# A change to a kernel

A Trainium2 kernel in raw Bass. Each change is traced through the code before it is run; then its result is given, and at the end why.

## The inputs

The reference program's inputs, by name, type and shape:

~~~text
x: float32 [32, 112, 512]
ctx_2048: float32 [32, 375, 512]
mask_BxS2_ik0: int32 [32, 375]
L0_attn_qkv: float32 [512, 1536]
L0_attn_o_proj: float32 [512, 512]
L0_attn_gamma: float32 [512]
L0_attn_beta: float32 [512]
L0_xattn_Wq: float32 [512, 512]
L0_xattn_bq: float32 [512]
L0_xattn_Wk: float32 [512, 512]
L0_xattn_bk: float32 [512]
L0_xattn_Wv: float32 [512, 512]
L0_xattn_bv: float32 [512]
L0_xattn_Wo: float32 [512, 512]
L0_xattn_bo: float32 [512]
L0_xattn_ln_gamma: float32 [512]
L0_xattn_ln_beta: float32 [512]
L0_xattn_residual_scale: float32 []
L0_ffn_w1: float32 [2048, 512]
L0_ffn_b1: float32 [2048]
L0_ffn_w2: float32 [512, 2048]
L0_ffn_b2: float32 [512]
~~~

## The kernel

This version passes the check below. Parts that the changes do not touch are left out, as marked.

~~~python
from contextlib import ExitStack
import concourse.bass as bass
from concourse import mybir
F32 = mybir.dt.float32
F32R = mybir.dt.float32r
BF16 = mybir.dt.bfloat16
I32 = mybir.dt.int32
ALU = mybir.AluOpType
ACT = mybir.ActivationFunctionType
AX_X = mybir.AxisListType.X
RMAX = bass.bass_isa.ReduceOp.max
B, S, D = 32, 112, 512
T = 375
TP = 376
P = 128
C = D // P
GB = 4
NG = B // GB
GT = GB * S
HD = 32
NJ = P // HD
TC = 3
TW = T // TC
HID = 2048
M = HID // P
# ... lines 26 to 31 left out
XSCALE = float(HD) ** -0.5
ASCALE = float(D) ** -0.5
RES = 4
PASSES = ((0, 0), (0, 1), (1, 0))
def wait(eng, sem, value):
    if isinstance(value, int) and value <= 0:
        return
    eng.wait_ge(sem, value)
# ... lines 40 to 47 left out
def span(start, n):
    return slice(start, start + n) if isinstance(start, int) else bass.ds(start, n)
class Names:
    def __init__(self, nc, ctx, tag):
        self.nc, self.ctx, self.tag = nc, ctx, tag
    def sb(self, name, shape, dt=F32):
        return self.ctx.enter_context(self.nc.sbuf_tensor(f"{self.tag}_{name}", shape, dt))
    def banks(self, name, n, dt=F32, width=512):
        return [self.ctx.enter_context(self.nc.psum_tensor(f"{self.tag}_{name}{i}", [P, width], dt)) for i in range(n)]
    def sem(self, name):
        return self.ctx.enter_context(self.nc.semaphore(f"{self.tag}_{name}"))
def row(ap, n=S):
    return ap.rearrange("(a d) -> a d", a=1).broadcast_to([n, ap.shape[0]])
def self_attention(nc, x, wqT, wkT, wvT, wo, gamma, beta, xwq, xbq, w1, w2, xw, ctxT, wraw, wA, wZ, wQ, w1q, w2q, sw1, sw2, x1_d, q_d):
    with ExitStack() as ctx:
# ... lines 63 to 66 left out
        gam, bet, bq = n.sb("gam", [P, C]), n.sb("bet", [P, C]), n.sb("bq", [P, C])
# ... lines 68 to 73 left out
        xhat, z, res, x1 = n.sb("xhat", [S, GB, D]), raw[2][0:S], raw[3][0:S], qraw[0:S]
# ... lines 75 to 80 left out
        pr = n.sb("pr", [S, GB, S])
# ... lines 82 to 85 left out
        st, mv, ve, rstd = (n.sb("st", [S, GB, 6]), n.sb("mv", [S, GB, 2]), n.sb("ve", [S, GB]), n.sb("rstd", [S, GB]))
# ... lines 87 to 94 left out
        zero_ok, const_ok = n.sem("zero_ok"), n.sem("const_ok")
# ... lines 96 to 103 left out
        q_done, qhi_ok, qlo_ok, q_out = n.sem("q_done"), n.sem("qhi_ok"), n.sem("qlo_ok"), n.sem("q_out")
# ... lines 105 to 110 left out
        q_v = q_d.rearrange("t (g b) p c s -> t g p b (c s)", b=GB)
        q_b = [t[:].bitcast(F32).rearrange("p b c s -> p b (c s)") for t in q]
        x1_v = x1_d.rearrange("(g b) s d -> g s b d", b=GB)
        def first(g):
            return isinstance(g, int) and g == 0
        def last(g):
            return isinstance(g, int) and g == NG - 1
        @block.sync
        def _(sp):
            for h in range(2):
                for k, w in enumerate((wqT, wkT)):
                    sp.dma_start(raw[k][:, 2 * h:2 * h + 2, :], w[:, 2 * h:2 * h + 2, :]).then_inc(w_in[h], 16)
            for k, w in enumerate((wvT, wo)):
                sp.dma_start(raw[2 + k][:], w).then_inc(w_in[2 + k], 16)
            for t, v in ((gam, gamma), (bet, beta), (bq, xbq)):
# ... lines 126 to 130 left out
            def unit(par, pair):
                src = (w1.rearrange("p (u c) i -> u p c i", c=C) if par == 0 else w2.rearrange("p u (c i) -> u p c i", c=C))
                sp.dma_start(wraw[:], src[pair]).then_inc(u_in, 16)
            unit(0, 0)
            def body(g, par, pair):
# ... lines 136 to 139 left out
                if not last(g):
                    sp.wait_ge(u_int, g + 1)
                    unit(1 - par, pair + par)
# ... lines 143 to 146 left out
                if not first(g):
                    sp.wait_ge(x1_ok, 4 * g)
                    sp.dma_start(x1_v[g - 1], x1).then_inc(x1_out, 16)
                    sp.wait_ge(qlo_ok, 4 * g)
                    for k in range(2):
                        sp.dma_start(q_v[k, g - 1], q_b[k]).then_inc(q_out, 16)
            steps(sp, body, NG, 2)
            sp.wait_ge(xw_lo, 2)
            sp.dma_start(wraw[:, :, 0:TP], ctxT[0]).then_inc(ctx_in, 16)
            sp.wait_ge(xw_lo, 3)
            sp.dma_start(raw[0][:], xw[2]).then_inc(xw_in[2], 16)
            sp.wait_ge(x1_ok, 4 * NG)
            sp.dma_start(x1_v[NG - 1], x1).then_inc(x1_out, 16)
            for c in range(C):
                sp.wait_ge(qlo_ok, 4 * (NG - 1) + c + 1)
                for k in range(2):
                    sp.dma_start(q_v[k, NG - 1, :, :, c * S:(c + 1) * S], q_b[k][:, :, c * S:(c + 1) * S]).then_inc(q_out, 16)
            sp.wait_ge(x1_out, 16 * NG)
            sp.wait_ge(q_out, 32 * (NG - 1) + 32 * C)
            sp.wait_ge(ctx_in, 16)
        @block.gpsimd
        def _(pool):
            for t, value in ((ident, 0.0), (identb, 0.0), (causal, 0.0), (half, -0.5)):
                nc.gpsimd.memset(t[:], value).then_inc(zero_ok, 1)
            pool.wait_ge(zero_ok, 4)
            for t in (ident, identb):
                nc.gpsimd.affine_select(out=t[:], in_=t[:], compare_op=ALU.not_equal, fill=1.0, base=0,
                                        pattern=[[-1, P]], channel_multiplier=1).then_inc(const_ok, 1)
# ... lines 175 to 184 left out
            def body(i, par, pair):
# ... lines 186 to 190 left out
        def by_batch(bank):
            return bank[:, 0:GT].rearrange("p (b s) -> p b s", b=GB)
        @block.scalar
        def _(act):
            for k in range(8):
                act.wait_ge(prod_done, k + 1)
                w = wA if k < 4 else wZ
                nc.scalar.copy(w[0][:, k % 4, :], bM[k % 2][:, 0:D]).then_inc(prod_hi, 1)
            act.wait_ge(small_in, 48)
            def queries(g):
                for c in range(C):
                    act.wait_ge(q_done, 4 * g + c + 1)
                    if c == 0:
                        wait(act, q_out, 32 * g)
                    nc.scalar.activation(q[0][:, :, c, :], by_batch(bM[c % 2]), ACT.Identity, bias=bq[:, c:c + 1]).then_inc(qhi_ok, 1)
            def x1_high(g):
                for c in range(C):
# ... lines 208 to 210 left out
                    nc.scalar.copy(x1T[0][:, c, :], bX[c][:, 0:GT]).then_inc(x1hi_ok, 1)
            def unit(g, par, pair, f):
                act.wait_ge(u_turn, 4 * g + f + 1)
                if par == 0:
                    nc.scalar.copy(w1q[:, f, span(pair * D, D)], bW[:, 0:D]).then_inc(u_ok, 1)
                else:
                    nc.scalar.copy(w2q[:, C * f:C * f + C, span(pair * P, P)],
                                   bW[:, 0:D].rearrange("p (m o) -> p m o", m=C)).then_inc(u_ok, 1)
            def turned(g):
                for c in range(C):
# ... lines 221 to 224 left out
                    nc.scalar.activation(xnT[:, c, :], bX[c][:, 0:GT], ACT.Identity,
                                         bias=bet[:, c:c + 1], scale=gam[:, c:c + 1]).then_inc(xnT_ok, 1)
            def body(g, par, pair):
                for c in range(C):
                    act.wait_ge(g_done, 4 * g + c + 1)
                    nc.scalar.copy(gT[:, c, :], bM[c % 2][:, 0:GT]).then_inc(g_ok, 1)
                unit(g, par, pair, 0)
                if not first(g):
                    x1_high(g - 1)
                unit(g, par, pair, 1)
                unit(g, par, pair, 2)
# ... lines 236 to 238 left out
                for j in range(GB):
                    nc.scalar.activation(pr[:, j, :], sc[:, j, :], ACT.Exp, bias=nbias[:, j:j + 1], scale=ASCALE,
                                         accum_out=rsum[:, j:j + 1]).then_inc(pr_ok, 1)
                wait(act, o_done, 4 * g)
                for j in range(GB):
                    act.wait_ge(z_done, 4 * g + j + 1)
                    nc.scalar.copy(z[:, j, :], bM[j % 2][0:S, 0:D]).then_inc(z_ok, 1)
                unit(g, par, pair, 3)
# ... lines 247 to 249 left out
                nc.scalar.copy(pT[:, :, :].rearrange("p b s -> p (b s)"), bP[0:S, 0:GT]).then_inc(pt_ok, 1)
# ... lines 251 to 257 left out
        def _(dve):
            def product_low(k):
                dve.wait_ge(prod_hi, k + 1)
                w = wA if k < 4 else wZ
                nc.vector.tensor_tensor(w[1][:, k % 4, :], bM[k % 2][:, 0:D], w[0][:, k % 4, :].bitcast(F32),
                                        ALU.subtract).then_inc(prod_lo, 1)
            def statistics(g, par):
                dve.wait_ge(x_in[par], 8 * (g - par) + 16)
                for j in range(GB):
                    nc.vector.bn_stats(st[:, j, :], xt[par][:, j, :]).then_inc(stat, 1)
                dve.wait_ge(stat, 8 * g + 4)
                dve.sem_inc(agg_go)
                for j in range(GB):
                    nc.vector.bn_aggr(mv[:, j, :], st[:, j, :]).then_inc(stat, 1)
                dve.wait_ge(stat, 8 * g + 8)
                nc.vector.tensor_scalar(ve[:], mv[:, :, 1], EPS, None, ALU.add).then_inc(ve_ok, 1)
            def normalise(g, par):
                dve.wait_ge(rstd_ok, g + 1)
                wait(dve, tx_done, 4 * g)
                for j in range(GB):
                    nc.vector.tensor_scalar(xhat[:, j, :], xt[par][:, j, :], mv[:, j, 0:1], rstd[:, j:j + 1],
                                            ALU.subtract, ALU.mult).then_inc(xhat_ok, 1)
            def x1_statistics(g, j):
                dve.wait_ge(res_ok, 4 * g + j + 1)
                nc.vector.bn_stats(st1[:, j, :], res[:, j, :]).then_inc(stat1, 1)
            def x1_norm(g):
# ... lines 284 to 291 left out
                nc.vector.tensor_scalar(ve1[:], mv1[:, :, 1], EPS / 4, None, ALU.add).then_inc(ve1_ok, 1)
# ... lines 293 to 295 left out
                for j in range(GB):
                    nc.vector.tensor_scalar(x1[:, j, :], res[:, j, :], mv1[:, j, 0:1], rstd1[:, j:j + 1],
                                            ALU.subtract, ALU.mult).then_inc(x1_ok, 1)
            def x1_low(g):
                for c in range(C):
                    dve.wait_ge(x1hi_ok, 4 * g + c + 1)
                    nc.vector.tensor_tensor(x1T[1][:, c, :], bX[c][:, 0:GT], x1T[0][:, c, :].bitcast(F32),
                                            ALU.subtract).then_inc(x1lo_ok, 1)
            def query_low(g):
                for c in range(C):
                    dve.wait_ge(qhi_ok, 4 * g + c + 1)
                    nc.vector.scalar_tensor_tensor(out=q[1][:, :, c, :], in0=by_batch(bM[c % 2]), scalar=bq[:, c:c + 1],
                                                   in1=q[0][:, :, c, :].bitcast(F32), op0=ALU.add,
                                                   op1=ALU.subtract).then_inc(qlo_ok, 1)
            def unit(g, par, pair):
                nch = C if par == 0 else 1
                scale = sw1[:, span(pair * C, C)] if par == 0 else sw2[:, span(pair, 1)]
                rows = wraw[:] if par == 0 else flat
                dve.wait_ge(u_in, 16 * (g + 1))
                nc.vector.tensor_reduce(wmax[:, 0:nch], rows, AX_X, ALU.max, apply_absolute_value=True).then_inc(u_step, 1)
                dve.wait_ge(u_step, 3 * g + 1)
                nc.vector.tensor_scalar(wstep[:, 0:nch], wmax[:, 0:nch], 1.0 / QMAX, QEPS, ALU.mult, ALU.max).then_inc(u_step, 1)
# ... lines 318 to 321 left out
                for c in range(C):
                    k = c if par == 0 else 0
                    nc.vector.tensor_scalar(wraw[:, c, :], wraw[:, c, :], winv[:, k:k + 1], ROUND, ALU.mult,
                                            ALU.add).then_inc(u_round, 1)
                dve.wait_ge(u_round, 4 * g + 4)
                wait(dve, u_turn, 4 * g)
                nc.vector.tensor_scalar(wint[:], flat, -ROUND, None, ALU.add).then_inc(u_int, 1)
            def cross_weights(i, src, w):
                dve.wait_ge(xw_in[i], 16)
                nc.vector.tensor_copy(w[0][:], src[:]).then_inc(xw_hi, 1)
# ... lines 332 to 341 left out
            def body(g, par, pair):
# ... lines 343 to 356 left out
                if not last(g):
                    normalise(g + 1, 1 - par)
                    unit(g + 1, 1 - par, pair + par)
# ... lines 360 to 363 left out
                nc.vector.tensor_scalar(rs2[:], rsum[:], 2.0, None, ALU.mult).then_inc(rs2_ok, 1)
# ... lines 365 to 371 left out
                for j in range(GB):
                    dve.wait_ge(o_done, 4 * g + j + 1)
                    nc.vector.scalar_tensor_tensor(out=res[:, j, :], in0=bO[j % 2][0:S, 0:D], scalar=rhalf[:, j:j + 1],
                                                   in1=xt[par][:, j, :], op0=ALU.mult, op1=ALU.add).then_inc(res_ok, 1)
# ... lines 376 to 385 left out
            nc.vector.tensor_tensor(wQ[1][:], qraw[:], wQ[0][:].bitcast(F32), ALU.subtract).then_inc(xw_lo, 1)
# ... lines 387 to 403 left out
        def _(pe):
            for k in range(8):
# ... lines 406 to 410 left out
                for c in range(C):
                    if k == 0 and c % 2 == 0:
                        pe.wait_ge(w_in[c // 2], 32)
                    mm = nc.tensor.matmul(bM[k % 2][:, 0:D], a[:, c, (k % 4) * P:(k % 4 + 1) * P], b[:, c, :],
                                          start=c == 0, stop=c == C - 1)
                mm.then_inc(prod_done, 1)
# ... lines 417 to 419 left out
            def product(out, lhs, rhs, done):
                for c in range(C):
                    for k, (l, r) in enumerate(PASSES):
                        mm = nc.tensor.matmul(out, lhs(l, c), rhs(r, c), start=c == 0 and k == 0,
                                              stop=c == C - 1 and k == len(PASSES) - 1)
                mm.then_inc(done, 1)
            def x1_turn(g):
                pe.wait_ge(x1_ok, 4 * g + 4)
                for c in range(C):
                    if c < 2:
                        pe.wait_ge(x1lo_ok if last(g) else xnT_ok, 4 * g - 3 + c if last(g) else 4 * g + 5 + c)
                    for j in range(GB):
                        mm = nc.tensor.transpose(bX[c][:, j * S:(j + 1) * S], x1[:, j, c * P:(c + 1) * P], ident[0:S, 0:S])
                    mm.then_inc(tx1_done, 1)
            def queries(g):
                for c in range(C):
                    if c == 0:
                        pe.wait_ge(x1lo_ok, 4 * g + 4)
                    if c >= 2:
                        pe.wait_ge(qlo_ok, 4 * g + c - 1)
                    elif last(g):
                        pe.wait_ge(qlo_ok, 4 * g - 1 + c)
# ... lines 442 to 445 left out
            def unit(g, par, f):
# ... lines 447 to 450 left out
                for j in range(C):
                    col = (j * D + f * P) if par == 0 else (f * C + j) * P
                    mm = nc.tensor.transpose(bW[:, j * P:(j + 1) * P], wint[:, col:col + P], identb[:])
                mm.then_inc(u_turn, 1)
            def turned(g):
                pe.wait_ge(xhat_ok, 4 * g + 4)
                for c in range(C):
                    if isinstance(g, int) and g < 2:
# ... lines 459 to 461 left out
                    for j in range(GB):
                        mm = nc.tensor.transpose(bX[c][:, j * S:(j + 1) * S], xhat[:, j, c * P:(c + 1) * P], ident[0:S, 0:S])
                    mm.then_inc(tx_done, 1)
            def body(g, par, pair):
                pe.wait_ge(xlo_ok, 4 * g + 4)
                for c in range(C):
                    if c >= 2:
                        pe.wait_ge(g_ok, 4 * g + c - 1)
                    elif isinstance(g, int) and g < 2:
                        wait(pe, z_ok, 4 * (g - 1) + 3 + c)
                    else:
                        pe.wait_ge(qlo_ok, 4 * (g - 2) + 3 + c)
# ... lines 474 to 481 left out
                for j in range(GB):
                    for c in range(C):
                        mm = nc.tensor.matmul(bS[0:S, j * S:(j + 1) * S], gT[:, c, j * S:(j + 1) * S],
                                              xnT[:, c, j * S:(j + 1) * S], start=c == 0, stop=c == C - 1)
                mm.then_inc(s_done, 1)
# ... lines 487 to 496 left out
                for j in range(GB):
                    mm = nc.tensor.transpose(bP[0:S, j * S:(j + 1) * S], pr[:, j, :], ident[0:S, 0:S])
                mm.then_inc(pt_done, 1)
# ... lines 500 to 513 left out
def cross_attention(nc, ctxT, maskT, craw, w, bk, bv, bo, ln_gamma, ln_beta, rscale, x1_d, q_d, x2_d, amax):
    with ExitStack() as ctx:
        n = Names(nc, ctx, "xa")
        bkt, bvt = n.sb("bk", [P, C]), n.sb("bv", [P, C])
        bot, gam, bet = n.sb("bo", [S, D]), n.sb("gam", [S, D]), n.sb("bet", [S, D])
        rsc, rs, rs2 = n.sb("rsc", [S, 1]), n.sb("rs", [S, 1]), n.sb("rs2", [S, 1])
# ... lines 520 to 536 stand in the diff
        bKV, bPV, bO = n.banks("bKV", 2), n.banks("bPV", 2), n.banks("bO", 1)[0]
        small_in, c_in = n.sem("small_in"), n.sem("c_in")
# ... lines 539 to 545 stand in the diff
        x1b_ok, y_ok, y2_ok, st2_ok, mv2_ok, ve2_ok, rstd2_ok = n.sem("x1b_ok"), n.sem("y_ok"), n.sem("y2_ok"), n.sem("st2_ok"), n.sem("mv2_ok"), n.sem("ve2_ok"), n.sem("rstd2_ok")
        x2_ok, amax_ok = n.sem("x2_ok"), n.sem("amax_ok")
        agg_go = n.sem("agg_go")
        block = ctx.enter_context(nc.Block())
        NSMALL = 7
        def last(b):
# ... lines 552 to 559 stand in the diff
                           (rsc, row(rscale)), (mask, maskT)):
# ... lines 561 to 572 stand in the diff
                    sp.wait_ge(clo_ok, b + 2)
                    sp.dma_start(craw, ctxT[b + 2]).then_inc(c_in, 16)
# ... lines 575 to 588 stand in the diff
        def _(pool):
# ... lines 590 to 603 stand in the diff
            def norm2(b):
                pool.wait_ge(ve2_ok, b + 1)
                nc.gpsimd.tensor_tensor(rstd2[:], ve2[:], half[0:S], ALU.pow).then_inc(rstd2_ok, 1)
            def body(b, par, pair):
                for h in range(C):
                    pool.wait_ge(pr_ok, 12 * b + 3 * h + 3)
                    wait(pool, ps_ok, 4 * b + h)
                    nc.gpsimd.tensor_tensor(psum01[:], pr[h % 2][:, 0, :], pr[h % 2][:, 1, :], ALU.add).then_inc(p01_ok, 1)
                    pool.wait_ge(p01_ok, 4 * b + h + 1)
                    wait(pool, sum_done, 4 * b + h - 1)
                    nc.gpsimd.tensor_tensor(psum[h % 2][:], psum01[:], pr[h % 2][:, 2, :], ALU.add).then_inc(ps_ok, 1)
# ... lines 615 to 620 left out
            steps(pool, body, B, 2)
            x1_beta(B - 1, 1)
            norm(B - 1)
            norm2(B - 1)
        @block.scalar
        def _(act):
# ... lines 627 to 633 stand in the diff
                    wait(act, pv_done, 4 * (b - 1))
                nc.scalar.copy(v[par][:, t, :], bKV[1 - par][0:TW, 0:D]).then_inc(v_ok, 1)
            for h in range(C):
# ... lines 637 to 642 stand in the diff
                    act.wait_ge(sc_done, s + 1)
# ... lines 644 to 650 stand in the diff
                        if h == 0:
                            values(b + 1, 1 - par, 0)
            steps(act, body, B, 2)
        @block.vector
        def _(dve):
            def split_high(b, par):
                wait(dve, c_in, 16 * b)
                wait(dve, k_done, 4 * (b - 1))
                wait(dve, v_done, 3 * (b - 1))
                nc.vector.tensor_copy(cx[par][0][:], craw).then_inc(chi_ok, 1)
            def split_low(b, par):
                dve.wait_ge(chi_ok, b + 1)
                nc.vector.tensor_tensor(cx[par][1][:], craw, cx[par][0][:].bitcast(F32), ALU.subtract).then_inc(clo_ok, 1)
# ... lines 664 to 668 left out
            nc.vector.tensor_scalar(top[:], keep[:], 0.5, E50, ALU.is_gt, ALU.mult).then_inc(top_ok, 1)
            dve.wait_ge(top_ok, 2)
            nc.vector.tensor_scalar(keep[:], top[:], EM50, None, ALU.max).then_inc(top_ok, 1)
            nc.vector.tensor_scalar(rs[:], rsc[:], 0.0, 0.3, ALU.max, ALU.min).then_inc(rs_ok, 1)
            dve.wait_ge(rs_ok, 1)
            nc.vector.tensor_tensor(rs2[:], rs[:], rs[:], ALU.mult).then_inc(rs_ok, 1)
# ... lines 675 to 683 stand in the diff
                dve.wait_ge(sum_done, s + 1)
                nc.vector.reciprocal(rinv[:], bank[:, S:2 * S]).then_inc(ri_ok, 1)
                dve.wait_ge(ri_ok, s + 1)
                nc.vector.tensor_tensor(at[:], bank[:, 0:S], rinv[:], ALU.mult).then_inc(at_ok, 1)
                dve.wait_ge(at_ok, s + 1)
                if h == 0:
                    wait(dve, o_done, b)
                nc.vector.tensor_scalar(cT[0][:, h, :], at[:], bvt[:, h:h + 1], None, ALU.add).then_inc(cthi_ok, 1)
                dve.wait_ge(cthi_ok, s + 1)
                nc.vector.scalar_tensor_tensor(out=cT[1][:, h, :], in0=at[:], scalar=bvt[:, h:h + 1],
                                               in1=cT[0][:, h, :].bitcast(F32), op0=ALU.add, op1=ALU.subtract).then_inc(ctlo_ok, 1)
            def tail1(b):
                dve.wait_ge(o_done, b + 1)
                nc.vector.tensor_tensor(dl[:], bO[0:S, 0:D], bot[:], ALU.add).then_inc(dl_ok, 1)
                dve.wait_ge(dl_ok, b + 1)
                nc.vector.bn_stats(st[:], dl[:]).then_inc(st_ok, 1)
                dve.wait_ge(st_ok, b + 1)
                dve.sem_inc(agg_go)
# ... lines 702 to 719 stand in the diff
                dve.wait_ge(mv2_ok, b + 1)
# ... lines 721 to 730 stand in the diff
            split_high(1, 1)
            split_low(1, 1)
            def body(b, par, pair):
                for h in range(C):
                    dve.wait_ge(exp_ok, 4 * b + h + 1)
                    for t in range(TC):
                        bound = keep[:, b * TC + t:b * TC + t + 1] if isinstance(b, int) else keep[:, bass.ds(b * TC + t, 1)]
                        nc.vector.tensor_scalar(pr[h % 2][:, t, :], pr[h % 2][:, t, :], EM50, bound, ALU.max, ALU.min).then_inc(pr_ok, 1)
                    if not first(b):
# ... lines 740 to 746 stand in the diff
                        attended(b, h - 1)
                    elif not first(b):
                        attended(b - 1, C - 1)
                    if h == 3 and not first(b):
                        tail3(b - 1, 1 - par)
                    if not (isinstance(b, int) and b >= B - 2):
                        if h == 0:
                            split_high(b + 2, par)
                        if h == 2:
                            split_low(b + 2, par)
# ... lines 757 to 763 stand in the diff
            def keys(b, par, m):
                if m == 0:
                    wait(pe, v_ok, 3 * b)
                    pe.wait_ge(clo_ok, b + 1)
                else:
                    pe.wait_ge(klo_ok, 4 * b + m)
                for c in range(C):
                    for k, (l, r) in enumerate(PASSES):
                        mm = nc.tensor.matmul(bKV[par][:, 0:TP], w["k"][l][:, c, m * P:(m + 1) * P], cx[par][r][:, c, :],
                                              start=c == 0 and k == 0, stop=c == C - 1 and k == 2)
                mm.then_inc(k_done, 1)
            def values(b, par, t):
                if t == 0:
                    wait(pe, klo_ok, 4 * b)
                else:
                    pe.wait_ge(v_ok, 3 * b + t)
                for c in range(C):
                    for k, (l, r) in enumerate(PASSES):
                        mm = nc.tensor.matmul(bKV[1 - par][0:TW, 0:D], cx[par][l][:, c, t * TW:(t + 1) * TW], w["v"][r][:, c, :],
                                              start=c == 0 and k == 0, stop=c == C - 1 and k == 2)
                mm.then_inc(v_done, 1)
            def output(b):
                pe.wait_ge(ctlo_ok, 4 * b + 4)
                wait(pe, dl_ok, b)
                for c in range(C):
                    for k, (l, r) in enumerate(PASSES):
                        mm = nc.tensor.matmul(bO[0:S, 0:D], cT[l][:, c, :], w["o"][r][:, c, :],
                                              start=c == 0 and k == 0, stop=c == C - 1 and k == 2)
                mm.then_inc(o_done, 1)
            pe.wait_ge(const_ok, 2)
            for h in range(C):
                keys(0, 0, h)
                if h < TC:
                    values(0, 0, h)
            def attend(b, par, h):
                s = 4 * b + h
                bank = bPV[h % 2]
                if h == 0:
                    pe.wait_ge(v_ok, 3 * b + 3)
                pe.wait_ge(pr_ok, 3 * s + 3)
                wait(pe, cthi_ok, s - 1)
# ... lines 805 to 831 stand in the diff
                    elif not first(b):
                        attend(b - 1, 1 - par, C - 1)
                    if h == 1 and not first(b):
                        output(b - 1)
                    if not last(b):
# ... lines 837 to 845 left out
            steps(pe, body, B, 2)
            attend(B - 1, 1, C - 1)
            sums(B - 1, C - 1)
            output(B - 1)
def ffn(nc, w1q, w2q, sw1, sw2, b1, b2, x2_d, amax, h_d, out):
    with ExitStack() as ctx:
# ... lines 852 to 855 left out
        ident, identf, ones = n.sb("ident", [P, P], BF16), n.sb("identf", [P, P]), n.sb("ones", [P, S])
# ... lines 857 to 869 left out
        st, mv, ve, rstd = n.sb("st", [S, GB, 6]), n.sb("mv", [S, GB, 2]), n.sb("ve", [S, GB]), n.sb("rstd", [S, GB])
# ... lines 871 to 873 left out
        zero_ok, const_ok = n.sem("zero_ok"), n.sem("const_ok")
# ... lines 875 to 881 left out
        y_ok, y2_ok, st_ok, mv_ok, ve_ok, rstd_ok, o_ok, o_out = (n.sem("y_ok"), n.sem("y2_ok"), n.sem("st_ok"), n.sem("mv_ok"),
# ... lines 883 to 886 left out
        x_v = x2_d.rearrange("(g b) s d -> g s b d", b=GB)
        out_v = out.rearrange("(g b) s d -> g s b d", b=GB)
        W = Q4 * GT
        def last(g):
            return isinstance(g, int) and g == NG - 1
        def hidden_quarter(g, k):
            g = g % RES if isinstance(g, int) else g
# ... lines 894 to 905 left out
        def _(sp):
# ... lines 907 to 923 left out
            def tokens(g, par):
                if not (isinstance(g, int) and g < 2):
# ... lines 926 to 943 left out
        def _(pool):
            nc.gpsimd.memset(ident[:], 0.0).then_inc(zero_ok, 1)
            nc.gpsimd.memset(identf[:], 0.0).then_inc(zero_ok, 1)
            nc.gpsimd.memset(xm[:], 0.0).then_inc(zero_ok, 1)
            nc.gpsimd.memset(ones[:], 1.0).then_inc(const_ok, 1)
            nc.gpsimd.memset(magic[:], ROUND).then_inc(const_ok, 1)
            nc.gpsimd.memset(half[:], -0.5).then_inc(const_ok, 1)
            pool.wait_ge(zero_ok, 3)
# ... lines 952 to 959 left out
            def body(g, par):
                pool.wait_ge(x2_in[par], 8 * (g - par) + 16)
                for j in range(GB):
                    nc.gpsimd.tensor_tensor(xt[par][:, j, :], xt[par][:, j, :], b2t[:], ALU.add).then_inc(x2b_ok, 1)
# ... lines 964 to 967 left out
        def _(act):
# ... lines 969 to 971 left out
            def hidden(g, par, where):
                for k in range(4):
                    for m in range(Q4):
# ... lines 975 to 979 left out
                        dst = hr[:, bass.ds(g * (M * GT) + i * GT, GT)] if where else hs[k % 2][:, m * GT:(m + 1) * GT]
                        nc.scalar.activation(dst, bF[i % 4][:, 0:GT], ACT.Gelu, bias=b1t[:, i:i + 1],
# ... lines 982 to 985 left out
            def rounded(g, par):
                for k in range(4):
                    if isinstance(g, int) and g >= RES and k == 0:
                        act.wait_ge(h_in[g - RES], 16)
                    h = hidden_quarter(g, k)
                    nc.scalar.activation(h, h, ACT.Identity, bias=magic[:, 0:1], scale=hx[:, 3:4]).then_inc(hrnd_ok, 1)
# ... lines 992 to 994 left out
        def _(dve):
# ... lines 996 to 1008 left out
            def absmax(g, par, where):
                for k in range(4):
                    dve.wait_ge(h_ok, M * g + Q4 * (k + 1))
                    src = hr[:, bass.ds(g * (M * GT) + k * W, W)] if where else hs[k % 2][:]
# ... lines 1013 to 1044 left out
            def narrow(g, k):
                dve.wait_ge(hrnd_ok, 4 * g + k + 1)
                wait(dve, q_used, 4 * (g - 1) + k + 1)
                src = hidden_quarter(g, k)
# ... lines 1049 to 1088 left out
        def _(pe):
            pe.wait_ge(const_ok, 5)
            pe.wait_ge(diag_ok, C)
            for c in range(C):
                mm = nc.tensor.matmul(bF[0][0:S, c * P:(c + 1) * P], ones[:], diag[:, c, :], start=True, stop=True)
            mm.then_inc(row_done, 1)
            pe.wait_ge(row_ok, 1)
            def turned(g):
                pe.wait_ge(xq_ok, 4 * g + 4)
                wait(pe, xqT_ok, 4 * g)
                for c in range(C):
                    for j in range(GB):
                        mm = nc.tensor.transpose(turn[c][:, j * S:(j + 1) * S], xq[:, j, c * P:(c + 1) * P], ident[0:S, 0:S])
                    mm.then_inc(xt_done, 1)
            def layer1(g, par):
                pe.wait_ge(xqT_ok, 4 * g + 4)
                for m in range(M):
                    wait(pe, h_ok, M * g + m - 3)
                    for c in range(C):
                        mm = nc.tensor.matmul(bF[m % 4][:, 0:GT], w1q[:, c, m * P:(m + 1) * P], xqT[par][:, c, :], start=c == 0, stop=c == C - 1)
# ... lines 1109 to 1115 left out
            def layer2(g, par):
# ... lines 1117 to 1119 left out
                for k in range(4):
                    pe.wait_ge(hq_ok, 4 * g + k + 1)
                    for j in range(GB):
                        for m in range(Q4):
                            mm = nc.tensor.matmul(bF[4 * par + j][0:S, 0:D], hq[k][:, m, j * S:(j + 1) * S], w2q[:, k * Q4 + m, :],
# ... lines 1125 to 1127 left out
def build(nc, a, out):
    x1_d = nc.dram_tensor("x1_scratch", [B, S, D], F32, kind="Internal").ap()
    q_d = nc.dram_tensor("q_scratch", [2, B, P, C, S], F32, kind="Internal").ap()
    x2_d = nc.dram_tensor("x2_scratch", [B, S, D], F32, kind="Internal").ap()
    h_d = nc.dram_tensor("h_scratch", [NG - RES, 4, P, M // 4 * GT], F32, kind="Internal").ap()
    weight = lambda ctx, name: [ctx.enter_context(nc.sbuf_tensor(f"{name}{i}", [P, C, D], F32R)) for i in range(2)]
    with ExitStack() as whole:
        w1q, w2q, sw1, sw2, amax = (whole.enter_context(nc.sbuf_tensor(name, shape, dt)) for name, shape, dt in (
# ... lines 1136 to 1181 left out
~~~

## The check

Each version is built for the chip and then run in the instruction-level simulator with its race detector on. The run must end, and the outputs must be finite and agree with the reference within bounds. A version can fail by a data race, a semaphore race, a deadlock, NaN or inf, wrong values, a read of memory that it has not written, or a refusal by the build. The simulator fills memory that was never written with NaN and refuses most reads of bytes that still belong to an earlier tile. The race detector takes semaphore waits and drains, with what follows from them, as order. Queue order serves between TensorE's matmuls and transposes, except in the row-tile case below; on another engine it does not order a compute instruction's write after an earlier compute instruction's read, whatever the distance. It also counts as data races, when nothing orders them, two engines on one PSUM bank and 32-partition quadrant, reads included; two matmuls from different row tiles of one tiling mode into one bank and quadrant; and two Pool instructions in which different Q7 cores both read or both write the same 16 partitions, the cores being counted from each operand's start partition. A wait on an engine's compute instruction covers its earlier compute instructions. Most reads of SBUF or PSUM bytes last written under another tensor's name are refused, padding included.

## Change 1, to the kernel above

~~~diff
--- before.py
+++ after.py
@@ -520,17 +520,16 @@
         half, ones = n.sb("half", [P, 1]), n.sb("ones", [P, HD])
         mask, keep, top = n.sb("mask", [TW, B * TC], I32), n.sb("keep", [TW, B * TC]), n.sb("top", [TW, B * TC])
         cx = [[n.sb(f"cx{p}{i}", [P, C, TP], F32R) for i in range(2)] for p in range(2)]
-        kT = [n.sb(f"kT{i}", [P, C, TP], F32R) for i in range(2)]
+        kS = [n.sb(f"kS{u}", [P, C, TP], F32R) for u in range(2)]
+        kl = [n.sb(f"kl{p}", [P, TP], F32R) for p in range(2)]
         v = [n.sb(f"v{p}", [TW, TC, D]) for p in range(2)]
-        qb = [[n.sb(f"qb{p}{i}", [P, C, NJ * S], F32R) for i in range(2)] for p in range(2)]
+        qs = [[[n.sb(f"qs{p}{u}{i}", [P, 2, C, S], F32R) for i in range(2)] for u in range(2)] for p in range(2)]
         pr = [n.sb(f"pr{i}", [TW, TC, NJ * S]) for i in range(2)]
         psum01, psum = n.sb("psum01", [TW, NJ * S]), [n.sb(f"psum{i}", [TW, NJ * S]) for i in range(2)]
         rinv, at = n.sb("rinv", [P, S]), n.sb("at", [P, S])
         cT = [n.sb(f"cT{i}", [P, C, S], F32R) for i in range(2)]
         x1 = [n.sb(f"x1{p}", [S, D]) for p in range(2)]
-        x1b = n.sb("x1b", [S, D])
-        dl, y, y2 = n.sb("dl", [S, D]), n.sb("y", [S, D]), n.sb("y2", [S, D])
-        x2 = [n.sb(f"x2{p}", [S, D]) for p in range(2)]
+        dl = n.sb("dl", [S, D])
         st, mv, ve, rstd, rr = n.sb("st", [S, 6]), n.sb("mv", [S, 2]), n.sb("ve", [S, 1]), n.sb("rstd", [S, 1]), n.sb("rr", [S, 1])
         st2, mv2, ve2, rstd2 = n.sb("st2", [S, 6]), n.sb("mv2", [S, 2]), n.sb("ve2", [S, 1]), n.sb("rstd2", [S, 1])
         bSC = ctx.enter_context(nc.psum_tensor("xa_bSC", [P, TC, 512], F32))
@@ -539,7 +538,7 @@
         x1_in, q_in, x2_out = ([n.sem(f"{k}{p}") for p in range(2)] for k in ("x1_in", "q_in", "x2_out"))
         const_ok, rs_ok, top_ok, zero_ok = n.sem("const_ok"), n.sem("rs_ok"), n.sem("top_ok"), n.sem("zero_ok")
         chi_ok, clo_ok = n.sem("chi_ok"), n.sem("clo_ok")
-        k_done, v_done, khi_ok, klo_ok, v_ok = n.sem("k_done"), n.sem("v_done"), n.sem("khi_ok"), n.sem("klo_ok"), n.sem("v_ok")
+        k_done, v_done, khi_ok, klo_ok, ks_ok, v_ok = n.sem("k_done"), n.sem("v_done"), n.sem("khi_ok"), n.sem("klo_ok"), n.sem("ks_ok"), n.sem("v_ok")
         sc_done, exp_ok, pr_ok, p01_ok, ps_ok = n.sem("sc_done"), n.sem("exp_ok"), n.sem("pr_ok"), n.sem("p01_ok"), n.sem("ps_ok")
         pv_done, sum_done, ri_ok, at_ok, cthi_ok, ctlo_ok = n.sem("pv_done"), n.sem("sum_done"), n.sem("ri_ok"), n.sem("at_ok"), n.sem("cthi_ok"), n.sem("ctlo_ok")
         o_done, dl_ok, st_ok, mv_ok, ve_ok, rstd_ok, rr_ok = n.sem("o_done"), n.sem("dl_ok"), n.sem("st_ok"), n.sem("mv_ok"), n.sem("ve_ok"), n.sem("rstd_ok"), n.sem("rr_ok")
@@ -552,8 +551,8 @@
             return isinstance(b, int) and b == B - 1
         def first(b):
             return isinstance(b, int) and b == 0
-        def q_v(i, b, j):
-            return q_d[i, b, j * HD:(j + 1) * HD]
+        def place(j):
+            return (j % 2) * 2 + j // 2
         @block.sync
         def _(sp):
             for t, src in ((bkt, bk), (bvt, bv), (bot, row(bo)), (gam, row(ln_gamma)), (bet, row(ln_beta)),
@@ -561,12 +560,15 @@
                 sp.dma_start(t[:], src).then_inc(small_in, 16)
             sp.wait_ge(clo_ok, 1)
             sp.dma_start(craw, ctxT[1]).then_inc(c_in, 16)
-            sp.wait_ge(zero_ok, 4)
+            sp.wait_ge(zero_ok, 8)
             def queries(b, par):
-                for i in range(2):
-                    for j in range(NJ):
-                        sp.dma_start(qb[par][i][j * HD:(j + 1) * HD, :, j * S:(j + 1) * S].bitcast(F32),
-                                     q_v(i, b, j)).then_inc(q_in[par], 16)
+                for j in range(NJ):
+                    own, pair = j * HD, (j // 2) * 2 * HD
+                    high, low = (t[:, j // 2].rearrange("p c s -> p (c s)").bitcast(F32) for t in qs[par][j % 2])
+                    src = [q_d[i, b, own:own + HD].rearrange("p c s -> p (c s)") for i in range(2)]
+                    for k in range(2):
+                        sp.dma_start(high[pair + k * HD:pair + (k + 1) * HD], src[0]).then_inc(q_in[par], 16)
+                    sp.dma_start(low[own:own + HD], src[1]).then_inc(q_in[par], 16)
             queries(0, 0)
             def body(b, par, pair):
                 if not (isinstance(b, int) and b >= B - 2):
@@ -575,14 +577,14 @@
                 if not last(b):
                     wait(sp, sc_done, 4 * b)
                     queries(b + 1, 1 - par)
-                wait(sp, x1b_ok, b - 1)
+                wait(sp, x2_out[par], 8 * (b - par))
                 sp.dma_start(x1[par][:], x1_d[b]).then_inc(x1_in[par], 16)
                 if not first(b):
                     sp.wait_ge(x2_ok, b)
-                    sp.dma_start(x2_d[b - 1], x2[1 - par][:]).then_inc(x2_out[1 - par], 16)
+                    sp.dma_start(x2_d[b - 1], x1[1 - par][:]).then_inc(x2_out[1 - par], 16)
             steps(sp, body, B, 2)
             sp.wait_ge(x2_ok, B)
-            sp.dma_start(x2_d[B - 1], x2[1][:]).then_inc(x2_out[1], 16)
+            sp.dma_start(x2_d[B - 1], x1[1][:]).then_inc(x2_out[1], 16)
             for k in range(2):
                 sp.wait_ge(x2_out[k], 8 * B)
         @block.gpsimd
@@ -590,14 +592,14 @@
             nc.gpsimd.memset(half[:], -0.5).then_inc(const_ok, 1)
             nc.gpsimd.memset(ones[:], 1.0).then_inc(const_ok, 1)
             for par in range(2):
-                for i in range(2):
-                    nc.gpsimd.memset(qb[par][i][:].bitcast(F32), 0.0).then_inc(zero_ok, 1)
+                for u in range(2):
+                    for i in range(2):
+                        nc.gpsimd.memset(qs[par][u][i][:].bitcast(F32), 0.0).then_inc(zero_ok, 1)
             pool.wait_ge(const_ok, 2)
             pool.wait_ge(small_in, 16 * NSMALL)
             def x1_beta(b, par):
                 pool.wait_ge(x1_in[par], 8 * (b - par) + 16)
-                wait(pool, y2_ok, b)
-                nc.gpsimd.tensor_tensor(x1b[:], x1[par][:], bet[:], ALU.add).then_inc(x1b_ok, 1)
+                nc.gpsimd.tensor_tensor(x1[par][:], x1[par][:], bet[:], ALU.add).then_inc(x1b_ok, 1)
             def norm(b):
                 pool.wait_ge(ve_ok, b + 1)
                 nc.gpsimd.tensor_tensor(rstd[:], ve[:], half[0:S], ALU.pow).then_inc(rstd_ok, 1)
@@ -627,7 +629,13 @@
             act.wait_ge(small_in, 16 * NSMALL)
             def keys(b, par, m):
                 act.wait_ge(k_done, 4 * b + m + 1)
-                nc.scalar.activation(kT[0][:, m, :], bKV[par][:, 0:TP], ACT.Identity, bias=bkt[:, m:m + 1]).then_inc(khi_ok, 1)
+                for u in range(2):
+                    nc.scalar.activation(kS[u][:, m, :], bKV[par][:, 0:TP], ACT.Identity, bias=bkt[:, m:m + 1]).then_inc(khi_ok, 1)
+            def keys_low(b, m):
+                act.wait_ge(klo_ok, 4 * b + m + 1)
+                for j in range(NJ):
+                    own, other = j * HD, (j ^ 1) * HD
+                    nc.scalar.copy(kS[j % 2][other:other + HD, m, :], kl[m % 2][own:own + HD, :].bitcast(F32)).then_inc(ks_ok, 1)
             def values(b, par, t):
                 act.wait_ge(v_done, 3 * b + t + 1)
                 if t == 0:
@@ -637,6 +645,7 @@
                 keys(0, 0, h)
                 if h < TC:
                     values(0, 0, h)
+                    keys_low(0, h)
             def body(b, par, pair):
                 for h in range(C):
                     s = 4 * b + h
@@ -644,7 +653,11 @@
                     wait(act, pv_done, s - 1)
                     wait(act, ps_ok, s - 1)
                     nc.scalar.activation(pr[h % 2][:], bSC[0:TW, :, 0:NJ * S], ACT.Exp, scale=XSCALE).then_inc(exp_ok, 1)
+                    if h == 0:
+                        keys_low(b, C - 1)
                     if not last(b):
+                        if h > 0:
+                            keys_low(b + 1, h - 1)
                         if h >= 2:
                             values(b + 1, 1 - par, h - 1)
                         keys(b + 1, 1 - par, h)
@@ -675,9 +688,10 @@
             dve.wait_ge(rs_ok, 2)
             dve.wait_ge(top_ok, 3)
             def key_low(b, par, m):
-                dve.wait_ge(khi_ok, 4 * b + m + 1)
-                nc.vector.scalar_tensor_tensor(out=kT[1][:, m, :], in0=bKV[par][:, 0:TP], scalar=bkt[:, m:m + 1],
-                                               in1=kT[0][:, m, :].bitcast(F32), op0=ALU.add, op1=ALU.subtract).then_inc(klo_ok, 1)
+                dve.wait_ge(khi_ok, 8 * b + 2 * m + 2)
+                wait(dve, ks_ok, 4 * (4 * b + m - 1))
+                nc.vector.scalar_tensor_tensor(out=kl[m % 2][:], in0=bKV[par][:, 0:TP], scalar=bkt[:, m:m + 1],
+                                               in1=kS[0][:, m, :].bitcast(F32), op0=ALU.add, op1=ALU.subtract).then_inc(klo_ok, 1)
             def attended(b, h):
                 s = 4 * b + h
                 bank = bPV[h % 2]
@@ -702,18 +716,18 @@
                 nc.vector.bn_aggr(mv[:], st[:]).then_inc(mv_ok, 1)
                 dve.wait_ge(mv_ok, b + 1)
                 nc.vector.tensor_scalar(ve[:], mv[:, 1:2], rs2[:, 0:1], EPS, ALU.mult, ALU.add).then_inc(ve_ok, 1)
-                nc.vector.scalar_tensor_tensor(out=y[:], in0=dl[:], scalar=mv[:, 0:1], in1=gam[:], op0=ALU.subtract,
+                nc.vector.scalar_tensor_tensor(out=dl[:], in0=dl[:], scalar=mv[:, 0:1], in1=gam[:], op0=ALU.subtract,
                                                op1=ALU.mult).then_inc(y_ok, 1)
-            def tail2(b):
+            def tail2(b, par):
                 dve.wait_ge(rstd_ok, b + 1)
                 nc.vector.tensor_tensor(rr[:], rstd[:], rs[:], ALU.mult).then_inc(rr_ok, 1)
                 dve.wait_ge(rr_ok, b + 1)
                 dve.wait_ge(y_ok, b + 1)
                 dve.wait_ge(x1b_ok, b + 1)
-                nc.vector.scalar_tensor_tensor(out=y2[:], in0=y[:], scalar=rr[:, 0:1], in1=x1b[:], op0=ALU.mult,
+                nc.vector.scalar_tensor_tensor(out=x1[par][:], in0=dl[:], scalar=rr[:, 0:1], in1=x1[par][:], op0=ALU.mult,
                                                op1=ALU.add).then_inc(y2_ok, 1)
                 dve.wait_ge(y2_ok, b + 1)
-                nc.vector.bn_stats(st2[:], y2[:]).then_inc(st2_ok, 1)
+                nc.vector.bn_stats(st2[:], x1[par][:]).then_inc(st2_ok, 1)
                 dve.wait_ge(st2_ok, b + 1)
                 dve.sem_inc(agg_go)
                 nc.vector.bn_aggr(mv2[:], st2[:]).then_inc(mv2_ok, 1)
@@ -721,10 +735,9 @@
                 nc.vector.tensor_scalar(ve2[:], mv2[:, 1:2], EPS, None, ALU.add).then_inc(ve2_ok, 1)
             def tail3(b, par):
                 dve.wait_ge(rstd2_ok, b + 1)
-                wait(dve, x2_out[par], 8 * (b - par))
-                nc.vector.tensor_scalar(x2[par][:], y2[:], mv2[:, 0:1], rstd2[:, 0:1], ALU.subtract, ALU.mult).then_inc(x2_ok, 1)
+                nc.vector.tensor_scalar(x1[par][:], x1[par][:], mv2[:, 0:1], rstd2[:, 0:1], ALU.subtract, ALU.mult).then_inc(x2_ok, 1)
                 dve.wait_ge(x2_ok, b + 1)
-                nc.vector.tensor_reduce(amax[:, bass.ds(b, 1)] if not isinstance(b, int) else amax[:, b:b + 1], x2[par][:], AX_X, ALU.max,
+                nc.vector.tensor_reduce(amax[:, bass.ds(b, 1)] if not isinstance(b, int) else amax[:, b:b + 1], x1[par][:], AX_X, ALU.max,
                                         apply_absolute_value=True).then_inc(amax_ok, 1)
             for h in range(C):
                 key_low(0, 0, h)
@@ -740,7 +753,7 @@
                         if h == 1:
                             tail1(b - 1)
                         if h == 2:
-                            tail2(b - 1)
+                            tail2(b - 1, 1 - par)
                     if not last(b):
                         key_low(b + 1, 1 - par, h)
                     if h > 0:
@@ -757,7 +770,7 @@
             steps(dve, body, B, 2)
             attended(B - 1, C - 1)
             tail1(B - 1)
-            tail2(B - 1)
+            tail2(B - 1, 1)
             tail3(B - 1, 1)
         @block.tensor
         def _(pe):
@@ -805,27 +818,29 @@
                 for t in range(TC):
                     for j in range(NJ):
                         mm = nc.tensor.matmul(bank[j * HD:(j + 1) * HD, 0:S], v[par][:, t, h * P + j * HD:h * P + (j + 1) * HD],
-                                              pr[h % 2][:, t, j * S:(j + 1) * S], start=t == 0, stop=t == TC - 1)
+                                              pr[h % 2][:, t, place(j) * S:(place(j) + 1) * S], start=t == 0, stop=t == TC - 1)
                 mm.then_inc(pv_done, 1)
             def sums(b, h):
                 s = 4 * b + h
                 bank = bPV[h % 2]
                 pe.wait_ge(ps_ok, s + 1)
                 for j in range(NJ):
-                    mm = nc.tensor.matmul(bank[j * HD:(j + 1) * HD, S:2 * S], ones[0:TW, :], psum[h % 2][:, j * S:(j + 1) * S],
+                    mm = nc.tensor.matmul(bank[j * HD:(j + 1) * HD, S:2 * S], ones[0:TW, :], psum[h % 2][:, place(j) * S:(place(j) + 1) * S],
                                           start=True, stop=True)
                 mm.then_inc(sum_done, 1)
             def body(b, par, pair):
                 for h in range(C):
                     s = 4 * b + h
                     if h == 0:
-                        pe.wait_ge(q_in[par], 64 * (b - par) + 128)
-                    pe.wait_ge(klo_ok, s + 1)
+                        pe.wait_ge(q_in[par], 96 * (b - par) + 192)
+                    pe.wait_ge(ks_ok, 4 * s + 4)
                     wait(pe, exp_ok, s)
                     for t in range(TC):
-                        for k, (l, r) in enumerate(PASSES):
-                            mm = nc.tensor.matmul(bSC[0:TW, t, 0:NJ * S], kT[l][:, h, t * TW:(t + 1) * TW], qb[par][r][:, h, :],
-                                                  start=k == 0, stop=k == 2)
+                        for u in range(2):
+                            for i in range(2):
+                                mm = nc.tensor.matmul(bSC[0:TW, t, 2 * u * S:2 * (u + 1) * S].rearrange("p (a s) -> p a s", a=2),
+                                                      kS[u][:, h, t * TW:(t + 1) * TW], qs[par][u][i][:, :, h, :],
+                                                      start=i == 0, stop=i == 1)
                     mm.then_inc(sc_done, 1)
                     if h > 0:
                         attend(b, par, h - 1)
~~~

### Trace

**Step 1. The diff, hunk by hunk.**
- Allocation: `kT` becomes `kS[u]` (two [P, C, TP]) plus `kl[p]` ([P, TP]). `qb` becomes `qs[par][u][i]`, [P, 2, C, S]. `x1b`, `y`, `y2`, `x2` disappear; `x1[par]` and `dl` stay.
- Semaphores: `ks_ok` is added.
- `q_v` is replaced by `place(j)`.
- sync: `zero_ok` target 8, twelve query DMAs per batch, the `x1` load waits `x2_out[par]`, stores read `x1`.
- Pool: eight memsets; `x1_beta` in place, its `y2_ok` wait removed.
- ACT: `keys` writes both `kS`; `keys_low` copies from `kl` across 32-partition blocks.
- DVE: `key_low` into `kl`; tail1/2/3 in place on `dl` and `x1[par]`; the `x2_out` wait leaves `tail3`.
- PE: `place(j)` columns, `q_in` at 96/192, a `ks_ok` wait, four score matmuls per t.

**Step 2. Is the packed score algebra right?** `keys` fills `kS[u]` with the high part everywhere. `keys_low` for j=0 puts low rows 0–31 into `kS[0]` rows 32–63; j=1 puts rows 32–63 into `kS[1]` rows 0–31; j=2 and j=3 do the same in the upper half. So `kS[0]` holds high and low of heads 0 and 2, and `kS[1]` those of heads 1 and 3. `queries` puts the high query of j into both blocks of its pair in slot j//2, and the low query into its own block only. The sum is kh·qh + kl·qh + kh·ql, the three products of `PASSES`. Columns `2*u*S` plus slot `a*S` equal `place(j)*S`: j=1 gives 2, j=2 gives 1. `attend` and `sums` use the same mapping.

**Step 3. PSUM flags and shapes.** The output is [125, 2, 112] at columns 0–223 or 224–447 of one bank, and the moving operand `qs[..][:, :, h, :]` is [128, 2, 112]. For u=1, `start` clears the bits of the whole bank. By the Trainium skill's PSUM page that clears bits, not data, and the u=0 group has already ended at i=1, so its sums stay.

**Step 4. Query counts and zeros.** 4·3 DMAs of 16 make 192 per batch. `96 * (b - par) + 192` gives 192 at b=0 and b=1, 384 at b=2, 3072 at b=31, which is 16·192. The unwritten blocks come from the eight memsets; `sp.wait_ge(zero_ok, 8)` precedes the first DMA. Reuse of `qs[1-par]` in sync body b follows `sc_done` 4b, which covers batch b-1.

**Step 5. The key chain.** `khi_ok` counts 2 per chunk, and `8 * b + 2 * m + 2` covers both copies, so DVE reads `bKV` after both ACT reads. `keys_low` waits `klo_ok`, hence it overwrites `kS[0]` after DVE's read and after both earlier ACT writes. `kl[m % 2]` is rewritten after `ks_ok` reaches 4·(4b+m-1): for b=0, m=2 that is 4, chunk 0; for b=1, m=0 it is 12, chunk 2; for b=1, m=1 it is 16, chunk 3. `keys(b+1, h)` overwrites chunk h after `act.wait_ge(sc_done, s + 1)`, so PE has read batch b's chunk.

The copies start at partitions 0, 32, 64 or 96 and span 32. Both sides are SBUF.

**Step 6. Can the new waits deadlock?** The prologue runs `keys_low(0, 0..2)`; chunk 3 is done at body 0, h=0. `key_low(0, 3)` needs `ks_ok` 8, met by chunks 0 and 1 in the prologue. `key_low(1, 1)` needs 16, which ACT body 0, h=0 gives. `key_low(1, 2)` needs 20, given by ACT at h=1. ACT at h waits on `key_low(b+1, h-1)` of the preceding DVE trip, and PE `keys` m=h already waits on that same `klo_ok`. PE s=4b+3 needs 16b+16, which ACT gives at h=0 of body b. No cycle shows.

**Step 7. `dl` in place.** `y` overwrites `dl` after `mv_ok`, which follows `st_ok`; `tail2` waits `y_ok` before reading. The next `tail1` rewrites `dl` after a DVE wait on `y2_ok` in the earlier `tail2`. Ordered.

**Step 8. `x1[par]` within a batch.** Load, then `x1_beta` after `x1_in`, `tail2` after `x1b_ok`, `bn_stats` after `y2_ok`, `tail3` after `rstd2_ok` (which follows `st2_ok` through `mv2_ok` and `ve2_ok`). The store follows `x2_ok`. The chain holds up to there.

**Step 9. What orders the next load of `x1[par]` after all of its readers?** `tail3` ends with two instructions. The `tensor_scalar` increments `x2_ok`; then `tensor_reduce(amax..., x1[par][:], ...)` reads the same buffer and increments `amax_ok`. The store reads it too. The next load waits `x2_out[par]` at `8 * (b - par)`, which covers the store. The store itself was issued on `x2_ok`, which the instruction before the reduce increments. So `x2_out` says nothing of the reduce.

Take b=2. `tail3(0, 0)` runs in DVE body 1 at h=3. Sync body 1 waits `x2_ok` 1 and stores `x1[0]`. Sync body 2 then goes through:
- `sp.wait_ge(clo_ok, 4)`: the fourth `split_low`, that of batch 3, issued in DVE body 1 at h=2, before `tail3`.
- `wait(sp, sc_done, 8)`: PE s=7, which needs `ks_ok` 32 (ACT body 1, h=0, on `klo_ok` 8) and `exp_ok` 7 (ACT h=2). PE's earlier `keys(2, 2)` needs `klo_ok` 10, from DVE body 1 at h=1. None of these follows DVE's h=3 `tail3`.
- `wait(sp, x2_out[0], 16)`: the store.

Then `sp.dma_start(x1[0][:], x1_d[2])` writes the bytes the reduce reads.

**Step 10. Does anything else close it?** A later DVE instruction would have to be awaited; DVE's next one is the clamp of body 2, h=0, and sync awaits nothing from it before this load. `amax_ok` is not awaited in the printed sync code. The removed buffers explain the change: formerly the reduce read `x2[par]`, which only DVE rewrote, while the load went to a separate `x1[par]`. `steps` is left out; its call takes one engine and a body, and nothing printed there makes sync wait for DVE. In time the reduce likely ends before the store's receipt, so values would be right, but that is no semaphore order.

**Step 11. Weighing.** The key packing, counts and slots close. The remaining fault is the unordered pair of the DVE `amax` reduce reading `x1[par]` and the sync queue's load of batch b into it, first at b=2 and on every schedule, since no wait links them. The forecast is a data race reported by the detector.

Verdict before the run: it fails with a data race (chance of passing: 8 in 100).

### Result

The version failed with a data race.

~~~text
RaceCondition: Single-core race (core 0)
WRITE(xa_x10) without proper synchronization with prior op READ(xa_x10) which is DVE instruction #585, but this WRITE is only synchronized with DVE instructions through #584. The current op is SDMA packets on HWDGE queue of SP (qSPDynamicHW) engines 0,1,2,3,4,5,6,7,8,9,10,11,12,13,14,15 (#122 on engine 0).
Prior Instruction I-4290 : DVE TensorReduce wait:S[xa_x2_ok]>=1 out=[dt.float32@amax_set:[[32, 112], [1, 1]]] in=[dt.float32@xa_x10_set:[[512, 112], [1, 512]]] op=AluOpType.max axis=AxisListType.X apply_absolute_value=True  update:S[xa_amax_ok]++1
Current Instruction I-3368 :  SP DMACopy out=[dt.float32@xa_x10_set:[[512, 112], [1, 512]], R64[SP_bcreg0_lo:SP_bcreg0_hi]] in=[dt.float32@x1_scratch_set:R[SP_tmp_3366][[512, 112], [1, 512]], R64[SP_bcreg0_lo:SP_bcreg0_hi]] queue=qSPDynamicHW mode=Copy oob_is_err=True cce_op=AluOpType.bypass single_packet=False ant_dge_precooked=True  update:S[xa_x1_in0]+=16
~~~

## Trying a fix

Step 9 found it: DVE #585 is `tail3`'s reduce, incrementing `xa_amax_ok`, while the SP load into `xa_x10` is synchronized only through #584, likely the `tensor_scalar` that increments `x2_ok`. The load needs the reduces of batches through b-2, hence `amax_ok` at b-1, beside the store wait.

~~~diff
--- before.py
+++ after.py
@@ -579,4 +579,5 @@
                     queries(b + 1, 1 - par)
                 wait(sp, x2_out[par], 8 * (b - par))
+                wait(sp, amax_ok, b - 1)
                 sp.dma_start(x1[par][:], x1_d[b]).then_inc(x1_in[par], 16)
                 if not first(b):
~~~

At b=2 the wait asks for 1, the reduce of batch 0; at b=31 it asks for 30, that of batch 29. DVE issues each directly after the `x2_ok` instruction whose store sync already awaits, so no cycle is added. The kept `x2_out` wait covers the store's read. The remaining risk is a fault later in the run that the early stop hid, in the key packing or the left-out lines; the printed counts there close. Chance of passing: 89 in 100.

The patched version passed the check.

The pass confirms that the load of `x1[par]` lacked an order behind the reduce; the patched version was not run on a chip. The patch cures the fault and keeps the merged buffers. It gives up only the freedom of that load to overlap the reduce of the same buffer. The final store needs no such wait, because no later load rewrites `x1[1]`. The pass shows no second fault behind the first.

## Why change 1 failed

The check takes semaphore waits, with what follows from them, as order, and a wait on an engine's compute instruction covers that instruction and its earlier compute instructions, not a later one. The Trainium skill's architecture page says the same of the engines: they run in parallel and synchronize only through semaphores.

Before the change the reduce read `x2[par]`, which only DVE rewrote; the load filled a separate `x1[par]`.

On a chip the engines are ordered only by semaphores, so the hazard is real in principle. The reduce has the whole store to finish in, so wrong values are unlikely; not run.

The trace in hindsight. The forecast was right. Step 9 decided it: it names the reduce, the load into `x1[0]` and the missing link through `x2_ok`, and the message reports that pair.

The numbers it rests on hold when recounted, as do those of step 4: 4·3·16 = 192 per batch for `q_in`, 16·192 = 3072 at b=31, and the `x2_out` target 16 at b=2.

Step 10 leans partly on `steps`, which is left out; the message settles that doubt. The patched version keeps the key packing and slot mapping of steps 2 to 6 unchanged, so those closures hold in the simulator.

To carry over. When separate buffers are merged into one updated in place, list every reader of the merged buffer, including a reduce issued after the instruction whose semaphore is awaited, and check that the next load is ordered after each of them, by its own waits or by what follows from them.
